# Moving the softmax-shift row transfers from the Activation queue to the SP queue, and reordering Vector and Tensor work in the pipelined decoder step

A Trainium2 kernel in raw Bass, reviewed for correctness before it was run.

## The reference

~~~python
import numpy as np
import jax
import jax.numpy as jnp
def _softmax(x, axis=-1):
    return jax.nn.softmax(x, axis=axis)
def _gelu(x):
    return jax.nn.gelu(x, approximate=True)
def _silu(x):
    return jax.nn.silu(x)
def _sigmoid(x):
    return jax.nn.sigmoid(x)
def _layernorm(x, axis=-1, eps=1e-05):
    m = jnp.mean(x, axis=axis, keepdims=True)
    v = jnp.var(x, axis=axis, keepdims=True)
    return (x - m) / jnp.sqrt(v + eps)
def _scatter_add(tgt, idx, src, axis=0):
    return tgt.at[idx].add(src)
def _segment_sum(src, seg, n):
    return jax.ops.segment_sum(src, seg, n)
kernel_name = 'mk_decoder_preln_d1_seqx_r8_f086fe'
def setup_inputs(seed: int=0):
    np.random.seed(seed)
    _w = jnp.asarray
    def _rec_inputs():
        import jax
        import jax.numpy as jnp
        _rk = jax.random.key(seed)
        x = -0.0005847 + 1 * jax.random.normal(jax.random.fold_in(_rk, 1), (64, 128, 128), jnp.float32)
        _lenS = 128 - jax.random.randint(jax.random.fold_in(_rk, 7), (64,), 0, max(1, 128 // 4) + 1, jnp.int32)
        _lenS2 = 77 - jax.random.randint(jax.random.fold_in(_rk, 8), (64,), 0, max(1, 77 // 4) + 1, jnp.int32)
        _ctx_1024P = jax.random.normal(jax.random.fold_in(_rk, 11), (64, 16, 128), jnp.float32)
        _ctx_1024c = jax.random.dirichlet(jax.random.fold_in(_rk, 511), 0.3 * jnp.ones((16,), jnp.float32), (64, 77))
        _ctx_1024t = jnp.einsum('bsk,bkd->bsd', _ctx_1024c, _ctx_1024P)
        _ctx_1024t = _ctx_1024t * jax.lax.rsqrt(jnp.mean(jnp.square(_ctx_1024t)) + 1e-12) * 0.953939
        ctx_1024 = 2.81802e-05 + 1.00001 * (_ctx_1024t + 0.3 * jax.random.normal(jax.random.fold_in(_rk, 611), (64, 77, 128), jnp.float32))
        _validS = jnp.arange(128)[None, :] < _lenS[:, None]
        _validS2 = jnp.arange(77)[None, :] < _lenS2[:, None]
        _causal = jnp.tril(jnp.ones((128, 128), dtype=bool))
        mask_BxS2_ik1 = jnp.where(jnp.broadcast_to(_validS2[:, :], (64, 77)), 1, 0).astype(jnp.int32)
        return (x, ctx_1024, mask_BxS2_ik1)
    x, ctx_1024, mask_BxS2_ik1 = _rec_inputs()
    def _L0_attn_setup():
        import jax, jax.numpy as jnp
        import numpy as np
        B, L, D_IN, D_OUT, H, WIN = (1, 256, 128, 128, 16, 64)
        D_H = D_OUT // H
        key = jax.random.key(seed)
        ks = jax.random.split(key, 5)
        s = 0.02
        return {'x': jax.random.normal(ks[0], (B, L, D_IN), dtype=jnp.float32), 'Wq': jax.random.normal(ks[1], (D_IN, D_OUT), dtype=jnp.float32) * s, 'Wk': jax.random.normal(ks[2], (D_IN, D_OUT), dtype=jnp.float32) * s, 'Wv': jax.random.normal(ks[3], (D_IN, D_OUT), dtype=jnp.float32) * s, 'Wo': jax.random.normal(ks[4], (D_OUT, D_IN), dtype=jnp.float32) * s}
    _L0_attn_all = _L0_attn_setup()
    _L0_attn_in = {k: v for k, v in _L0_attn_all.items() if k in ('Wq', 'Wk', 'Wv', 'Wo')}
    del _L0_attn_all
    def _L0_xattn_setup():
        import jax, jax.numpy as jnp
        import numpy as np
        DIM = 128
        NUM_HEADS = 16
        HEAD_DIM = DIM // NUM_HEADS
        SCALE = HEAD_DIM ** (-0.5)
        def _split_heads(x):
            B, L, _ = x.shape
            return x.reshape(B, L, NUM_HEADS, HEAD_DIM).transpose(0, 2, 1, 3)
        key = jax.random.key(seed)
        ks = jax.random.split(key, 12)
        B, Q, S = (4, 900, 512)
        inp = {'query_vectors': jax.random.normal(ks[0], (B, Q, DIM), jnp.float32), 'key_input_flatten': jax.random.normal(ks[1], (B, S, DIM), jnp.float32), 'value_input_flatten': jax.random.normal(ks[2], (B, S, DIM), jnp.float32), 'attention_mask': jax.random.randint(ks[3], (B, S), 0, 2, jnp.int32), 'Wq': jax.random.normal(ks[4], (DIM, DIM), jnp.float32) * 0.02, 'bq': jnp.zeros((DIM,), jnp.float32), 'Wk': jax.random.normal(ks[5], (DIM, DIM), jnp.float32) * 0.02, 'bk': jnp.zeros((DIM,), jnp.float32), 'Wv': jax.random.normal(ks[6], (DIM, DIM), jnp.float32) * 0.02, 'bv': jnp.zeros((DIM,), jnp.float32), 'Wo': jax.random.normal(ks[7], (DIM, DIM), jnp.float32) * 0.02, 'bo': jnp.zeros((DIM,), jnp.float32)}
        return inp
    _L0_xattn_all = _L0_xattn_setup()
    _L0_xattn_in = {k: v for k, v in _L0_xattn_all.items() if k in ('Wq', 'bq', 'Wk', 'bk', 'Wv', 'bv', 'Wo', 'bo')}
    del _L0_xattn_all
    def _L0_ffn_setup():
        import jax, jax.numpy as jnp
        import numpy as np
        DIM = 128
        def _reference_tuple_inner(x, W_r, W_k, W_v, mu_r, mu_k):
            B, T, C = x.shape
            x_prev = jnp.concatenate([jnp.zeros((B, 1, C), x.dtype), x[:, :-1, :]], axis=1)
            xr = mu_r * x + (1.0 - mu_r) * x_prev
            xk = mu_k * x + (1.0 - mu_k) * x_prev
            r = jax.nn.sigmoid(jnp.einsum('btc,dc->btd', xr, W_r))
            k = jnp.einsum('btc,dc->btd', xk, W_k)
            k_act = jnp.square(jax.nn.relu(k))
            out = r * jnp.einsum('btc,dc->btd', k_act, W_v)
            new_state = x[:, -1, :]
            return (out, new_state)
        key = jax.random.key(seed)
        ks = jax.random.split(key, 6)
        B, T, C = (8, 256, DIM)
        x = jax.random.normal(ks[0], (B, T, C), dtype=jnp.float32)
        s = 1.0 / np.sqrt(C)
        W_r = jax.random.uniform(ks[1], (C, C), jnp.float32, -s, s)
        W_k = jax.random.uniform(ks[2], (C, C), jnp.float32, -s, s)
        W_v = jax.random.uniform(ks[3], (C, C), jnp.float32, -s, s)
        mu_r = jax.random.uniform(ks[4], (C,), jnp.float32)
        mu_k = jax.random.uniform(ks[5], (C,), jnp.float32)
        return {'x': x, 'W_r': W_r, 'W_k': W_k, 'W_v': W_v, 'mu_r': mu_r, 'mu_k': mu_k}
    _L0_ffn_all = _L0_ffn_setup()
    _L0_ffn_in = {k: v for k, v in _L0_ffn_all.items() if k in ('W_r', 'W_k', 'W_v', 'mu_r', 'mu_k')}
    del _L0_ffn_all
    return {'x': x, 'ctx_1024': ctx_1024, 'mask_BxS2_ik1': mask_BxS2_ik1, 'L0_attn_Wq': _L0_attn_in['Wq'], 'L0_attn_Wk': _L0_attn_in['Wk'], 'L0_attn_Wv': _L0_attn_in['Wv'], 'L0_attn_Wo': _L0_attn_in['Wo'], 'L0_xattn_Wq': _L0_xattn_in['Wq'], 'L0_xattn_bq': _L0_xattn_in['bq'], 'L0_xattn_Wk': _L0_xattn_in['Wk'], 'L0_xattn_bk': _L0_xattn_in['bk'], 'L0_xattn_Wv': _L0_xattn_in['Wv'], 'L0_xattn_bv': _L0_xattn_in['bv'], 'L0_xattn_Wo': _L0_xattn_in['Wo'], 'L0_xattn_bo': _L0_xattn_in['bo'], 'L0_ffn_W_r': _L0_ffn_in['W_r'], 'L0_ffn_W_k': _L0_ffn_in['W_k'], 'L0_ffn_W_v': _L0_ffn_in['W_v'], 'L0_ffn_mu_r': _L0_ffn_in['mu_r'], 'L0_ffn_mu_k': _L0_ffn_in['mu_k']}
def reference(x, ctx_1024, mask_BxS2_ik1, L0_attn_Wq, L0_attn_Wk, L0_attn_Wv, L0_attn_Wo, L0_xattn_Wq, L0_xattn_bq, L0_xattn_Wk, L0_xattn_bk, L0_xattn_Wv, L0_xattn_bv, L0_xattn_Wo, L0_xattn_bo, L0_ffn_W_r, L0_ffn_W_k, L0_ffn_W_v, L0_ffn_mu_r, L0_ffn_mu_k):
    import jax
    import jax.numpy as jnp
    def _L0_attn_ref(x, Wq, Wk, Wv, Wo):
        import jax, jax.numpy as jnp
        import numpy as np
        B, L, D_IN, D_OUT, H, WIN = (1, 256, 128, 128, 16, 64)
        D_H = D_OUT // H
        Bx, Lx, _ = x.shape
        W = min(WIN, Lx)
        scale = D_H ** (-0.5)
        def split_heads(t):
            return t.reshape(Bx, Lx, H, D_H).transpose(0, 2, 1, 3)
        q = split_heads(x @ Wq)
        k = split_heads(x @ Wk)
        v = split_heads(x @ Wv)
        offsets = jnp.arange(W) - (W - 1)
        idx = jnp.arange(Lx)[:, None] + offsets[None, :]
        invalid = idx < 0
        idx = jnp.clip(idx, 0, Lx - 1)
        k_win = jnp.take(k, idx, axis=2)
        v_win = jnp.take(v, idx, axis=2)
        scores = jnp.einsum('bhld,bhlwd->bhlw', q, k_win) * scale
        scores = jnp.where(invalid[None, None, :, :], -jnp.inf, scores)
        attn = jax.nn.softmax(scores, axis=-1)
        ctx = jnp.einsum('bhlw,bhlwd->bhld', attn, v_win)
        ctx = ctx.transpose(0, 2, 1, 3).reshape(Bx, Lx, D_OUT)
        return ctx @ Wo
    def _L0_xattn_ref(query_vectors, key_input_flatten, value_input_flatten, attention_mask, Wq, bq, Wk, bk, Wv, bv, Wo, bo):
        import jax, jax.numpy as jnp
        import numpy as np
        DIM = 128
        NUM_HEADS = 16
        HEAD_DIM = DIM // NUM_HEADS
        SCALE = HEAD_DIM ** (-0.5)
        def _split_heads(x):
            B, L, _ = x.shape
            return x.reshape(B, L, NUM_HEADS, HEAD_DIM).transpose(0, 2, 1, 3)
        B, Q, D = query_vectors.shape
        q = _split_heads(query_vectors @ Wq.T + bq) * SCALE
        k = _split_heads(key_input_flatten @ Wk.T + bk)
        v = _split_heads(value_input_flatten @ Wv.T + bv)
        scores = jnp.einsum('bhqd,bhsd->bhqs', q, k)
        scores = scores + attention_mask.astype(scores.dtype)[:, None, None, :] * -100.0
        probs = jax.nn.softmax(scores, axis=-1)
        ctx = jnp.einsum('bhqs,bhsd->bhqd', probs, v)
        ctx = ctx.transpose(0, 2, 1, 3).reshape(B, Q, D)
        return ctx @ Wo.T + bo
    def _L0_ffn_ref(x, W_r, W_k, W_v, mu_r, mu_k):
        import jax, jax.numpy as jnp
        import numpy as np
        DIM = 128
        def _reference_tuple_inner(x, W_r, W_k, W_v, mu_r, mu_k):
            B, T, C = x.shape
            x_prev = jnp.concatenate([jnp.zeros((B, 1, C), x.dtype), x[:, :-1, :]], axis=1)
            xr = mu_r * x + (1.0 - mu_r) * x_prev
            xk = mu_k * x + (1.0 - mu_k) * x_prev
            r = jax.nn.sigmoid(jnp.einsum('btc,dc->btd', xr, W_r))
            k = jnp.einsum('btc,dc->btd', xk, W_k)
            k_act = jnp.square(jax.nn.relu(k))
            out = r * jnp.einsum('btc,dc->btd', k_act, W_v)
            new_state = x[:, -1, :]
            return (out, new_state)
        return _reference_tuple_inner(x, W_r, W_k, W_v, mu_r, mu_k)[0]
    x = x + _L0_attn_ref(_layernorm(x, axis=-1), L0_attn_Wq, L0_attn_Wk, L0_attn_Wv, L0_attn_Wo)
    x = x + _L0_xattn_ref(_layernorm(x, axis=-1), ctx_1024, ctx_1024, mask_BxS2_ik1, L0_xattn_Wq, L0_xattn_bq, L0_xattn_Wk, L0_xattn_bk, L0_xattn_Wv, L0_xattn_bv, L0_xattn_Wo, L0_xattn_bo)
    x = x + _L0_ffn_ref(_layernorm(x, axis=-1), L0_ffn_W_r, L0_ffn_W_k, L0_ffn_W_v, L0_ffn_mu_r, L0_ffn_mu_k)
    return x
_drawn_inputs = setup_inputs
def setup_inputs(seed=0):
    import zlib
    import numpy as np
    out = dict(_drawn_inputs(seed))
    spreads = {'L0_xattn_bq': (0.0, 0.8),
     'L0_xattn_bk': (0.0, 0.8),
     'L0_xattn_bv': (0.0, 0.343),
     'L0_xattn_bo': (0.0, 0.1)}
    factors = {'L0_attn_Wq': 8.0,
     'L0_attn_Wk': 8.0,
     'L0_attn_Wv': 5.227,
     'L0_attn_Wo': 5.173,
     'L0_xattn_Wq': 8.0,
     'L0_xattn_Wk': 8.0,
     'L0_ffn_W_r': 3.171,
     'L0_ffn_mu_r': 6.277}
    for name, (base, spread) in spreads.items():
        noise = np.random.default_rng([zlib.crc32(name.encode()), seed]).standard_normal(out[name].shape)
        drawn = base * np.exp(spread * noise) if base else spread * noise
        out[name] = jnp.asarray(drawn.astype(out[name].dtype))
    for name, factor in factors.items():
        out[name] = (out[name] * factor).astype(out[name].dtype)
    return out
~~~

## The kernel before

This version passed the check below.

Parts that the change does not touch are left out, as marked.

~~~python
from contextlib import ExitStack
import concourse.bass as bass
from concourse import mybir
F32 = mybir.dt.float32
BF16 = mybir.dt.bfloat16
I32 = mybir.dt.int32
ALU = mybir.AluOpType
ACT = mybir.ActivationFunctionType
AX_X = mybir.AxisListType.X
P = 128
BATCH, T, D = 64, 128, 128
TC = 77
H, DH = 16, 8
G = H // 2
QB = 4
NQ = BATCH // QB
NT, NC = QB * T, QB * TC
WIN = 64
HALF = T // 2
SCALE = float(DH) ** -0.5
EPS = 1e-5
MASKED = -1e30
MASK_WEIGHT = -100.0
QPART = (0, 1, 2, 0, 1, 0)
KPART = (0, 0, 0, 1, 1, 2)
NSTACK = 2 * len(QPART) * DH
SHIFT_SELF = NSTACK
BIAS_CROSS = NSTACK
SHIFT_CROSS = NSTACK + 3
ST_SLOT = (0, 1, 0, 1, 0, 0, 0, 0)
def decoder_layer(nc, x, ctx, mask, wq, wk, wv, wo, cwq, cbq, cwk, cbk, cwv, cbv, cwo, cbo,
# ... lines 32 to 35 left out
    def scratch(name, shape):
        return nc.dram_tensor(name, shape, BF16).ap()
# ... lines 38 to 43 left out
    with ExitStack() as stack:
        def sb(name, shape, dt=F32):
            return stack.enter_context(nc.sbuf_tensor(name, shape, dt))
        def sem(name):
            return stack.enter_context(nc.semaphore(name))
# ... lines 49 to 121 left out
        score = [stack.enter_context(nc.psum_tensor(f"score{n}", [P, 1024], F32)) for n in range(2)]
        sums = [stack.enter_context(nc.psum_tensor(f"sums{n}", [P, 4, T], F32)) for n in range(2)]
        proj = [stack.enter_context(nc.psum_tensor(f"proj{n}", [P, 512], F32)) for n in range(2)]
# ... lines 125 to 242 left out
        def _(sp):
            for n, w in enumerate((wq, wk, wv, wo, cwq, cwk, cwv, cwo, fwr, fwk, fwv)):
                sp.dma_start(w_raw[:, n, :], w).then_inc(w_in, 16)
            for n, b in enumerate((cbq, cbk, cbv)):
                sp.dma_start(bias_rows[:, n, :], b.rearrange("(o d) -> o d", o=1)).then_inc(small_in, 16)
            for n, m in enumerate((mu_r, mu_k)):
                sp.dma_start(mu[:, n:n + 1], m.rearrange("(d o) -> d o", o=1)).then_inc(small_in, 16)
            sp.dma_start(cbo_wide[:, :], cbo.partition_broadcast(P)).then_inc(small_in, 16)
            sp.dma_start(mask_in[:, :], mask.rearrange("(n b) s -> n (b s)", b=QB)).then_inc(mask_loaded, 16)
            sp.wait_ge(zeros_made, 4)
            for r in range(4):
                sp.dma_start(cq_stack[BIAS_CROSS:BIAS_CROSS + 3, r // 2, 4 * (r % 2):4 * (r % 2) + 4]
                             .rearrange("p g b q -> p (g b q)"),
                             ck_stack[BIAS_CROSS:BIAS_CROSS + 3]
# ... lines 257 to 272 left out
            def store_key_rows(parts, scr, stored):
                for a in range(2):
                    for c, part in enumerate(KPART):
                        if part == 0 and c or part == 1 and KPART[c - 1] == 1:
                            continue
                        n = KPART.count(part)
                        sp.dma_start(scr[a, c:c + n].rearrange("c d g t -> (d g) c t"),
                                     parts[HALF * a:HALF * a + HALF, part:part + 1, :]
                                     .to_broadcast([HALF, n, parts.shape[2]])).then_inc(stored, 16)
            def stack_keys(scr, dst, stacked):
# ... lines 283 to 286 left out
            def step(s, tail, back, body, head):
                t, u, n = s - 2, s - 1, s + 1
                if head:
                    if body:
                        sp.wait_ge(ln_out[0], QB * n)
                        sp.wait_ge(x_kept, n)
                    sp.dma_start(x_in[:, :, :], x_quads[n] if isinstance(s, int) else x_quads[1:][s])\
                        .then_inc(x_loaded, 16)
                if body:
                    if later(s):
                        sp.wait_ge(ctxT_made, s)
                    sp.dma_start(ctx_in[:, :, :], ctx_quads[s]).then_inc(ctx_loaded, 16)
                if tail:
                    sp.wait_ge(y_ready, t + 1)
                    sp.dma_start(out_quads[t], y_out[:, :, :]).then_inc(y_stored, 16)
                if head:
                    sp.wait_ge(q_lo, n + 1)
                    store_parts(q_parts[:, :, :], q_scr, q_stored)
                    sp.wait_ge(k_lo, n + 1)
                    store_key_rows(k_parts[:, :, :], k_scr, k_stored)
                    if body:
                        sp.wait_ge(sT_made, 8 * s + 8)
                    else:
                        sp.wait_ge(zeros_made, 4)
                    sp.wait_ge(q_stored, 32 * n + 32)
                    stack_queries(q_scr, q_stack[:, :, :, :, :], q_stacked)
                    sp.wait_ge(k_stored, 96 * n + 96)
                    stack_keys(k_scr, k_stack[:, :, :, :], k_stacked)
                if body:
                    sp.wait_ge(ck_lo, s + 1)
                    store_key_rows(ck_parts[:, :, :], ck_scr, ck_stored)
                    sp.wait_ge(cq_lo, s + 1)
                    store_parts(cq_parts[:, :, :], cq_scr, cq_stored)
                    if back:
                        sp.wait_ge(csT_made, 8 * u + 8)
                    else:
                        sp.wait_ge(ones_rows, 64)
                        sp.wait_ge(bias_stored, 16 * G)
                    sp.dma_start(ck_stack[BIAS_CROSS:BIAS_CROSS + 3].rearrange("p g b k -> p (g b k)"),
                                 bias_quads[s]).then_inc(cbias_in, 16)
                    sp.wait_ge(ck_stored, 96 * s + 96)
                    stack_keys(ck_scr, ck_stack[:, :, :, :], ck_stacked)
                    sp.wait_ge(cq_stored, 32 * s + 32)
                    stack_queries(cq_scr, cq_stack[:, :, :, :, :], cq_stacked)
            schedule(sp, step)
            sp.wait_ge(y_stored, 16 * NQ)
        @block.gpsimd
        def _(pool):
# ... lines 335 to 351 left out
            def low_part(parts, rest, left, mid, lo, stored, count, q):
# ... lines 353 to 356 left out
                nc.gpsimd.tensor_tensor(parts[:, 2, :], rest[:, :], parts[:, 1, :], ALU.subtract)\
                    .then_inc(lo, 1)
            def step(s, tail, back, body, head):
                t, u, n = s - 2, s - 1, s + 1
                if head:
                    rstd_of(0, n)
                if tail:
# ... lines 364 to 374 left out
                if body:
                    rstd_of(1, s)
                if head:
                    low_part(q_parts, q_rest, q_left, q_mid, q_lo, q_stored, 32, n)
                    low_part(k_parts, k_rest, k_left, k_mid, k_lo, k_stored, 96, n)
# ... lines 380 to 394 left out
        def _(act):
            act.wait_ge(w_turned, 2)
            for n in (CQ, CK, CV, CO, FR, FK, FV):
# ... lines 398 to 402 left out
                else:
                    nc.scalar.activation(wT[:, n, :], src, ACT.Copy, scale=0.5 if n == FV else 1.0)\
                        .then_inc(w_ready, 1)
            def high_part(parts, src, made, stored, count, hi, q, bias=None):
                act.wait_ge(made, q + 1)
                if later(q):
                    act.wait_ge(stored, count * q)
                if bias is None:
                    nc.scalar.activation(parts[:, 0, :], src, ACT.Copy).then_inc(hi, 1)
                else:
                    nc.scalar.activation(parts[:, 0, :], src, ACT.Identity, bias=bias).then_inc(hi, 1)
            def mid_part(parts, rest, left, mid, q):
                act.wait_ge(left, q + 1)
                nc.scalar.activation(parts[:, 1, :], rest[:, :], ACT.Copy).then_inc(mid, 1)
            def step(s, tail, back, body, head):
                t, u, n = s - 2, s - 1, s + 1
                def exp_self(k):
                    act.wait_ge(sT_made, 8 * s + k + 1)
                    if k >= 2:
                        act.wait_ge(pv_done, 8 * s + k - 1)
                    elif later(s):
                        act.wait_ge(pv_done, 8 * s)
                    nc.scalar.activation(probs[:, k % 2].rearrange("p g a q -> p (g a q)"),
                                         score[ST_SLOT[k]][:, :], ACT.Exp).then_inc(exp_done, 1)
                def exp_cross(k):
                    act.wait_ge(csT_made, 8 * u + k + 1)
                    if k >= 2:
                        act.wait_ge(cpv_done, 8 * u + k - 1)
                    elif later(u):
                        act.wait_ge(cpv_done, 8 * u)
                    nc.scalar.activation(cprobs[0:TC, k % 2].rearrange("p g a q -> p (g a q)"),
                                         score[k % 2][0:TC, :], ACT.Exp).then_inc(cexp_done, 1)
                if body:
                    for k in range(3):
# ... lines 437 to 461 left out
                if body:
                    exp_self(6)
                    exp_self(7)
                if back:
                    act.wait_ge(cmaxT_made, u + 1)
                    if later(u):
                        act.wait_ge(cmax_mid_ready, u)
                        act.wait_ge(cshift_in, 64 * u)
                    nc.scalar.activation(cmax_f[:, :], proj[1][0:2 * G * QB, 0:T], ACT.Copy)\
                        .then_inc(cmax_f_ready, 1)
                    act.wait_ge(cmax_f_ready, u + 1)
                    nc.scalar.activation(cmax_hi[:, :], cmax_f[:, :], ACT.Copy).then_inc(cmax_hi_ready, 1)
                    act.wait_ge(cmax_hi_ready, u + 1)
                    for a in range(2):
                        act.dma_start(cq_stack[SHIFT_CROSS + 2 * a:SHIFT_CROSS + 2 * a + 1, a]
                                      .rearrange("o g b q -> o (g b) q"),
                                      cmax_hi[32 * a:32 * a + 32, :]).then_inc(cshift_in, 16)
                    act.wait_ge(cmax_mid_ready, u + 1)
                    for a in range(2):
                        act.dma_start(cq_stack[SHIFT_CROSS + 2 * a + 1:SHIFT_CROSS + 2 * a + 2, a]
                                      .rearrange("o g b q -> o (g b) q"),
                                      cmax_mid[32 * a:32 * a + 32, :]).then_inc(cshift_in, 16)
                if head:
                    act.wait_ge(xnT_made, n + 1)
                    if later(n):
                        act.wait_ge(v_made, n)
                    nc.scalar.activation(xnT[:, :], proj[1][:, :], ACT.Copy).then_inc(xnT_ready, 1)
                    act.wait_ge(x_loaded, 16 * n + 16)
                    if body:
                        act.wait_ge(x1_ready, s + 1)
                    nc.scalar.activation(x_res[:, :, :], x_in[:, :, :], ACT.Copy).then_inc(x_kept, 1)
                    high_part(q_parts, proj[0][:, :], q_made, q_stored, 32, q_hi, n)
                    high_part(k_parts, proj[1][:, :], k_made, k_stored, 96, k_hi, n)
                    mid_part(q_parts, q_rest, q_left, q_mid, n)
# ... lines 496 to 520 left out
                if head:
                    act.wait_ge(maxT_made, n + 1)
                    if later(n):
                        act.wait_ge(max_mid_ready, n)
                        act.wait_ge(shift_in, 64 * n)
                    for i in range(2):
                        nc.scalar.activation(max_f[:, :, HALF * i:HALF * i + HALF],
                                             proj[0][32 * i:32 * i + 32, 0:T]
                                             .rearrange("p (a q) -> p a q", a=2), ACT.Copy)\
                            .then_inc(max_f_ready, 1)
                    act.wait_ge(max_f_ready, 2 * n + 2)
                    nc.scalar.activation(max_hi[:, :, :], max_f[:, :, :], ACT.Copy).then_inc(max_hi_ready, 1)
                    act.wait_ge(max_hi_ready, n + 1)
                    for a in range(2):
                        act.dma_start(q_stack[SHIFT_SELF + 2 * a:SHIFT_SELF + 2 * a + 1, a]
                                      .rearrange("o g b q -> o (g b) q"),
                                      max_hi[:, a, :]).then_inc(shift_in, 16)
                    act.wait_ge(max_mid_ready, n + 1)
                    for a in range(2):
                        act.dma_start(q_stack[SHIFT_SELF + 2 * a + 1:SHIFT_SELF + 2 * a + 2, a]
                                      .rearrange("o g b q -> o (g b) q"),
                                      max_mid[:, a, :]).then_inc(shift_in, 16)
                if back:
                    exp_cross(7)
            act.wait_ge(bias_ready, 3)
            schedule(act, step)
        @block.vector
        def _(dve):
            nc.vector.memset(q_stack[:, :, :, :, :], 0.0).then_inc(zeros_made, 1)
            nc.vector.memset(cq_stack[:, :, :, :, :], 0.0).then_inc(zeros_made, 1)
            nc.vector.memset(k_stack[:, :, :, :], 1.0).then_inc(zeros_made, 1)
            nc.vector.memset(ck_stack[:, :, :, :], 1.0).then_inc(zeros_made, 1)
            nc.vector.memset(v_heads[:, :, :, :], 0.0).then_inc(consts_made, 1)
            nc.vector.memset(cv_heads[:, :, :, :], 0.0).then_inc(consts_made, 1)
# ... lines 555 to 609 left out
            dve.wait_ge(setup_dve, 10)
            def moments_of(n, src, q):
                for b in range(QB):
                    nc.vector.bn_stats(stats[n][:, b, :], src[:, b, :]).then_inc(ln_stats[n], 1)
                dve.wait_ge(ln_stats[n], QB * q + QB)
                if later(q):
# ... lines 616 to 627 left out
                nc.vector.tensor_tensor(var_eps[n][:, :], mo[:, 4], mo[:, 5], ALU.add).then_inc(ln_moments[n], 1)
            def norm_of(n, src, q, turned):
                dve.wait_ge(ln_rstd[n], q + 1)
                if later(q):
                    dve.wait_ge(turned, q)
                for b in range(QB):
                    nc.vector.tensor_scalar(xn[n][:, b, :], src[:, b, :], moments[n][:, 3, b:b + 1],
                                            rstd[n][:, b:b + 1], ALU.subtract, ALU.mult).then_inc(ln_out[n], 1)
            def rest_of(src, parts, rest, hi, lo, left, q, bias=None):
                dve.wait_ge(hi, q + 1)
                if later(q):
                    dve.wait_ge(lo, q)
                if bias is None:
                    nc.vector.tensor_tensor(rest[:, :], src, parts[:, 0, :], ALU.subtract).then_inc(left, 1)
                else:
                    nc.vector.scalar_tensor_tensor(out=rest[:, :], in0=src, scalar=bias, in1=parts[:, 0, :],
                                                   op0=ALU.add, op1=ALU.subtract).then_inc(left, 1)
            def spread(values, src, rows, made, pv, ready, q):
                dve.wait_ge(made, q + 1)
                if later(q):
# ... lines 648 to 652 left out
            def normalize(b, q, pv, inv, inv_ready, att, ready, used):
                dve.wait_ge(pv, 8 * q + 2 * b + 2)
                if b >= 2:
                    dve.wait_ge(ready, 4 * q + b - 1)
                elif later(q):
                    dve.wait_ge(ready, 4 * q)
                nc.vector.reciprocal(inv[:, b % 2, :], sums[b % 2][:, 1, :]).then_inc(inv_ready, 1)
                dve.wait_ge(inv_ready, 4 * q + b + 1)
                if later(q) and b == 0:
                    dve.wait_ge(used, q)
                nc.vector.tensor_tensor(att[:, b, :], sums[b % 2][:, 0, :], inv[:, b % 2, :], ALU.mult)\
                    .then_inc(ready, 1)
            def step(s, tail, back, body, head):
                t, u, n = s - 2, s - 1, s + 1
                def max_self(k):
                    dve.wait_ge(s_made, 6 * n + k + 1)
                    if k == 0 and later(n):
                        dve.wait_ge(maxT_made, n)
                    bb, kind = 2 * (k // 3), k % 3
# ... lines 672 to 675 left out
                    else:
                        nc.vector.tensor_reduce(neg_max[:, 0, :, bb:bb + 2].rearrange("p g b -> p b g"),
                                                score[k % 2][:, :].rearrange("p (b g k) -> p b g k", b=2, g=G),
                                                AX_X, ALU.max, negate=True).then_inc(max_taken, 1)
                def max_cross(k):
                    b, a = k // 2, k % 2
                    dve.wait_ge(cs_made, 8 * u + k + 1)
                    if k == 0 and later(u):
                        dve.wait_ge(cmaxT_made, u)
                    src = score[1][:, :].rearrange("p (n c) -> p n c", n=2)[:, :, 0:4 * TC]\
                        .rearrange("p n (i k) -> p n i k", k=TC)
                    nc.vector.tensor_reduce(cneg_max[:, a, :, b].rearrange("p (n i) -> p n i", n=2), src,
                                            AX_X, ALU.max, negate=True).then_inc(cmax_taken, 1)
                def normalize_self(b):
# ... lines 690 to 692 left out
                if body:
                    normalize_self(0)
                if head:
                    dve.wait_ge(x_loaded, 16 * n + 16)
                    moments_of(0, x_in, n)
                if tail:
                    dve.wait_ge(mix_part, 2 * t + 2)
                    if later(t):
                        dve.wait_ge(fk_made, t)
                        dve.wait_ge(fr_made, t)
                    for m in (1, 0):
                        nc.vector.scalar_tensor_tensor(out=mixed[:, m],
                                                       in0=proj[0][:, :].rearrange("p (b t) -> p b t", b=QB),
                                                       scalar=mu[:, m:m + 1], in1=mix_a[:, m],
                                                       op0=ALU.mult, op1=ALU.add).then_inc(mix_ready, 1)
                if body:
                    normalize_self(1)
                if back:
                    for k in range(4):
                        max_cross(k)
                if body:
                    normalize_self(2)
                if back:
                    max_cross(4)
                if tail:
                    dve.wait_ge(gate_tanh_ready, t + 1)
                    dve.wait_ge(fv_made, t + 1)
                    if later(t):
                        dve.wait_ge(y_ready, t)
                    nc.vector.scalar_tensor_tensor(out=y_gated[:, :], in0=gate_tanh[:, :], scalar=1.0,
                                                   in1=proj[0][:, :], op0=ALU.add, op1=ALU.mult)\
                        .then_inc(y_gated_ready, 1)
                if back:
                    max_cross(5)
                    max_cross(6)
                if head:
                    norm_of(0, x_in, n, xnT_made)
                if back:
                    max_cross(7)
                if body:
                    normalize_self(3)
                if back:
                    dve.wait_ge(cmax_hi_ready, u + 1)
                    nc.vector.tensor_tensor(cmax_mid[:, :], cmax_f[:, :], cmax_hi[:, :], ALU.subtract)\
                        .then_inc(cmax_mid_ready, 1)
                if body:
                    dve.wait_ge(o_made, s + 1)
                    if later(s):
                        dve.wait_ge(x1b_ready, s)
                        dve.wait_ge(ln_out[1], QB * s)
# ... lines 743 to 746 left out
                    moments_of(1, x1, s)
                if head:
                    rest_of(proj[0][:, :], q_parts, q_rest, q_hi, q_lo, q_left, n)
                    rest_of(proj[1][:, :], k_parts, k_rest, k_hi, k_lo, k_left, n)
                if body:
                    norm_of(1, x1, s, xcT_made)
                if head:
                    spread(v_heads, proj[0], P, v_made, pv_done, v_ready, n)
                if back:
                    normalize_cross(0)
                    normalize_cross(1)
                if body:
                    rest_of(proj[1][:, 0:NC], ck_parts, ck_rest, ck_hi, ck_lo, ck_left, s, bias_cols[:, 1:2])
                    rest_of(proj[0][:, :], cq_parts, cq_rest, cq_hi, cq_lo, cq_left, s, bias_cols[:, 0:1])
                if head:
                    max_self(0)
                if back:
                    normalize_cross(2)
                if head:
                    for k in range(1, 6):
                        max_self(k)
                    dve.wait_ge(max_hi_ready, n + 1)
                    nc.vector.tensor_tensor(max_mid[:, :, :], max_f[:, :, :], max_hi[:, :, :], ALU.subtract)\
                        .then_inc(max_mid_ready, 1)
                if back:
                    normalize_cross(3)
                    dve.wait_ge(co_made, u + 1)
                    dve.wait_ge(x1b_ready, u + 1)
                    if later(u):
                        dve.wait_ge(y_ready, u)
                        dve.wait_ge(ln_out[2], QB * u)
                    nc.vector.tensor_tensor(x2[:, :, :], proj[1][:, :].rearrange("p (b d) -> p b d", b=QB),
                                            x1b[:, :, :], ALU.add).then_inc(x2_ready, 1)
                    dve.wait_ge(x2_ready, u + 1)
                    moments_of(2, x2, u)
                if body:
                    spread(cv_heads, proj[0], TC, cv_made, cpv_done, cv_ready, s)
                if back:
                    norm_of(2, x2, u, xeT_made)
            def v_diag(heads, b, rows):
                flat = heads[0:rows, b].rearrange("p (g i) c -> p g (i c)", i=4)
# ... lines 788 to 792 left out
        def _(pe):
# ... lines 794 to 810 left out
            pe.wait_ge(setup_dve, 8)
            def turn(dst, src, rows):
                for b in range(QB):
                    last = nc.tensor.transpose(dst[:, rows * b:rows * b + rows], src[0:rows, b, :],
                                               ident[0:rows, 0:rows])
                return last
            def score_max_self(k):
                bb, kind = 2 * (k // 3), k % 3
                dst = score[k % 2]
                if kind < 2:
# ... lines 821 to 824 left out
                    for g in range(G):
                        for a in range(2):
                            last = nc.tensor.matmul(dst[HALF * a:HALF * a + HALF, T * g:T * g + T],
                                                    q_stack[0:NSTACK, a, g, b, HALF:T],
                                                    k_stack[0:NSTACK, g, b, :], start=False, stop=(g % 4 == 3))
                else:
                    for n in range(2):
                        nc.tensor.matmul(dst[:, 512 * n:512 * n + 512], pick_lo[:, :, :], band_lo[:, :, :],
                                         start=True, stop=False)
                        for g in range(G):
                            c = 512 * n + HALF * g
                            for a in range(2):
                                last = nc.tensor.matmul(dst[HALF * a:HALF * a + HALF, c:c + HALF],
                                                        q_stack[0:NSTACK, a, g, bb + n, 0:HALF],
                                                        k_stack[0:NSTACK, g, bb + n, 0:HALF],
                                                        start=False, stop=(g == G - 1))
                last.then_inc(s_made, 1)
            def attend(k, probs_in, values, ready, ready_value, done):
# ... lines 843 to 845 left out
                for a in range(2):
                    for g in range(4):
                        nc.tensor.matmul(dst[32 * g:32 * g + 32, 0, :], values[:, b, 4 * g + 2 * j + a, :],
                                         probs_in[:, k % 2, g, a, :], start=(j == 0 and a == 0),
                                         stop=(j == 1 and a == 1), tile_position=(0, 32 * g),
                                         skip_group_check=True)
                for a in range(2):
                    for g in range(4):
                        last = nc.tensor.matmul(dst[32 * g:32 * g + 32, 1, :], head_ones[:, 2 * j + a, :],
                                                probs_in[:, k % 2, g, a, :], start=False,
                                                stop=(j == 1 and a == 1), tile_position=(0, 32 * g),
                                                skip_group_check=True)
                last.then_inc(done, 1)
            def project_out(att, w, ready, q, dst, made):
                for b in range(QB):
                    pe.wait_ge(ready, QB * q + b + 1)
                    last = nc.tensor.matmul(dst[:, D * b:D * b + D], att[:, b, :], wT[:, w, :],
                                            start=True, stop=True)
                last.then_inc(made, 1)
            def step(s, tail, back, body, head):
                t, u, n = s - 2, s - 1, s + 1
                def self_slot(k):
                    if k == 0:
                        pe.wait_ge(q_stacked, 96 * n + 96)
                        pe.wait_ge(k_stacked, 32 * n + 32)
                    if k >= 2:
                        pe.wait_ge(max_taken, 6 * n + k - 1)
                    score_max_self(k)
                def cross_slot(k):
                    b, a = k // 2, k % 2
                    if k == 0:
                        pe.wait_ge(cq_stacked, 96 * u + 96)
                        pe.wait_ge(ck_stacked, 32 * u + 32)
                        pe.wait_ge(cbias_in, 16 * u + 16)
                    else:
                        pe.wait_ge(cmax_taken, 8 * u + k)
                    for g in range(G):
                        c = 512 * (g // 4) + TC * (g % 4)
                        last = nc.tensor.matmul(score[1][:, c:c + TC], cq_stack[0:SHIFT_CROSS, a, g, b, :],
                                                ck_stack[0:SHIFT_CROSS, g, b, :], start=True, stop=True)
                    last.then_inc(cs_made, 1)
                def self_scores(k):
                    b, j = k // 2, k % 2
                    dst = score[ST_SLOT[k]]
                    if 2 <= k < 5:
                        pe.wait_ge(exp_done, 8 * s + k - 1)
                    elif k >= 5:
                        pe.wait_ge(exp_done, 8 * s + k)
                    for m in range(2):
                        nc.tensor.matmul(dst[:, 512 * m:512 * m + 512], band[:, 0, :], ident_bf[:, :, :],
                                         start=True, stop=False)
                    for i in range(4):
                        g = 2 * i + j
                        last = nc.tensor.matmul(dst[:, 256 * i:256 * i + 256], k_stack[:, g, b, :],
                                                q_stack[:, :, g, b, :], start=False, stop=(i % 2 == 1))
                    last.then_inc(sT_made, 1)
                def attend_self(k):
                    if k >= 4 and k % 2 == 0:
                        pe.wait_ge(att_ready, 4 * s + k // 2 - 1)
                    attend(k, probs, v_heads, exp_done, 8 * s + k + 1, pv_done)
                def cross_scores(k):
                    b, j = k // 2, k % 2
                    if 2 <= k < 6:
                        pe.wait_ge(cexp_done, 8 * u + k - 1)
                    elif k >= 6 and head:
                        pe.wait_ge(max_taken, 6 * n + k - 1)
                    elif k >= 6:
                        pe.wait_ge(cexp_done, 8 * u + k - 1)
                    for i in range(4):
                        g = 2 * i + j
                        last = nc.tensor.matmul(score[k % 2][0:TC, 256 * i:256 * i + 256], ck_stack[:, g, b, :],
                                                cq_stack[:, :, g, b, :], start=True, stop=True)
                    last.then_inc(csT_made, 1)
                def attend_cross(k):
                    if k >= 4 and k % 2 == 0:
                        pe.wait_ge(catt_ready, 4 * u + k // 2 - 1)
                    attend(k, cprobs, cv_heads, cexp_done, 8 * u + k + 1, cpv_done)
                def mix_turn():
                    pe.wait_ge(ln_out[2], QB * t + QB)
                    if back:
                        pe.wait_ge(cv_ready, QB * s)
                    else:
                        pe.wait_ge(y_gated_ready, t)
# ... lines 929 to 946 left out
                if body:
                    pe.wait_ge(shift_in, 64 * s + 64)
                    self_scores(0)
                    self_scores(1)
# ... lines 951 to 988 left out
                if body:
                    if tail:
                        pe.wait_ge(y_gated_ready, t + 1)
                    elif back:
                        pe.wait_ge(cv_ready, QB * s)
                    else:
                        pe.wait_ge(max_f_ready, 2)
                    project_out(attT, SO, att_ready, s, proj[0], o_made)
                if head:
                    pe.wait_ge(ln_out[0], QB * n + QB)
                    if back:
                        pe.wait_ge(cmax_f_ready, u + 1)
                    elif body:
                        pe.wait_ge(k_left, n)
                    turn(proj[1], xn[0], T).then_inc(xnT_made, 1)
                    pe.wait_ge(xnT_ready, n + 1)
                    if body:
                        pe.wait_ge(x1_ready, s + 1)
                    nc.tensor.matmul(proj[0][:, :], wT[:, SQ, :], xnT[:, :], start=True, stop=True)\
                        .then_inc(q_made, 1)
                    nc.tensor.matmul(proj[1][:, :], wT[:, SK, :], xnT[:, :], start=True, stop=True)\
                        .then_inc(k_made, 1)
                    pe.wait_ge(q_left, n + 1)
                    for b in range(QB):
                        last = nc.tensor.matmul(proj[0][:, D * b:D * b + D], xnT[:, T * b:T * b + T], wT[:, SV, :],
                                                start=True, stop=True)
                    last.then_inc(v_made, 1)
                if back:
                    pe.wait_ge(cshift_in, 64 * u + 64)
                    pe.wait_ge(cv_ready, QB * u + QB)
                    cross_scores(0)
                    cross_scores(1)
                    attend_cross(0)
                    cross_scores(2)
                    attend_cross(1)
                    cross_scores(3)
                if body:
                    pe.wait_ge(ctx_loaded, 16 * s + 16)
                    if head:
                        pe.wait_ge(k_left, n + 1)
                    else:
                        pe.wait_ge(cmax_f_ready, u + 1)
                    turn(proj[1], ctx_in, TC).then_inc(ctxT_made, 1)
                if back:
                    attend_cross(2)
                    cross_scores(4)
                if body:
                    pe.wait_ge(ln_out[1], QB * s + QB)
                    pe.wait_ge(x1_ready, s + 1)
                    if head:
                        pe.wait_ge(v_ready, QB * n + QB)
                    turn(proj[0], xn[1], T).then_inc(xcT_made, 1)
                if back:
                    attend_cross(3)
                    cross_scores(5)
                if body:
                    pe.wait_ge(ctxT_ready, s + 1)
                    nc.tensor.matmul(proj[1][:, 0:NC], wT[:, CK, :], ctxT[:, :], start=True, stop=True)\
                        .then_inc(ck_made, 1)
                if back:
                    attend_cross(4)
                if body:
                    pe.wait_ge(xcT_ready, s + 1)
                    nc.tensor.matmul(proj[0][:, :], wT[:, CQ, :], xcT[:, :], start=True, stop=True)\
                        .then_inc(cq_made, 1)
                if head:
                    self_slot(0)
                if back:
                    attend_cross(5)
                if head:
                    for k in range(1, 6):
                        self_slot(k)
                if back:
                    cross_scores(6)
                if head:
                    pe.wait_ge(max_taken, 6 * n + 6)
                    if body:
                        pe.wait_ge(cq_left, s + 1)
                    else:
                        pe.wait_ge(v_ready, QB)
                    nc.tensor.transpose(proj[0][:, 0:T], neg_max[:, :, :, :], ident[:, :]).then_inc(maxT_made, 1)
                if back:
                    cross_scores(7)
                    attend_cross(6)
                if body:
                    pe.wait_ge(cq_left, s + 1)
                    if head:
                        pe.wait_ge(max_f_ready, 2 * n + 2)
                    for b in range(QB):
# ... lines 1078 to 1080 left out
                if back:
                    attend_cross(7)
                    if body:
                        pe.wait_ge(ck_left, s + 1)
# ... lines 1085 to 1088 left out
_INS = ['x', 'ctx_1024', 'mask_BxS2_ik1', 'L0_attn_Wq', 'L0_attn_Wk', 'L0_attn_Wv', 'L0_attn_Wo',
        'L0_xattn_Wq', 'L0_xattn_bq', 'L0_xattn_Wk', 'L0_xattn_bk', 'L0_xattn_Wv', 'L0_xattn_bv',
        'L0_xattn_Wo', 'L0_xattn_bo', 'L0_ffn_W_r', 'L0_ffn_W_k', 'L0_ffn_W_v', 'L0_ffn_mu_r', 'L0_ffn_mu_k']
_OUTS = [((BATCH, T, D), 'float32')]
def kernel(**inputs):
# ... lines 1094 to 1099 left out
    for name in _INS:
        a = _np.ascontiguousarray(inputs[name])
        arrays[f"in_{name}_dram"] = a
        args.append(nc.dram_tensor(f"in_{name}_dram", a.shape, _mybir.dt.from_np(a.dtype), kind="ExternalInput").ap())
    for i, (shape, dtype) in enumerate(_OUTS):
        dt = _mybir.dt.from_np(_np.dtype(dtype))
        args.append(nc.dram_tensor(f"out_{i}_dram", shape, dt, kind="ExternalOutput").ap())
# ... lines 1107 to 1111 left out
~~~

## The change

The change takes the eight small DMAs per step that place the row-max shifts into `cq_stack` and `q_stack` off the Activation queue. The SP queue issues them instead, so ScalarE no longer stalls on VectorE's low-part subtraction between its exponentials. VectorE normalises the next quad earlier and runs its six self-attention maxima in one block. TensorE issues the first two cross-score groups before the V projection and the six self slots back to back, with one added wait that protects `score[1]`.

~~~diff
--- before.py
+++ after.py
@@ -298,8 +298,16 @@
                     sp.dma_start(ctx_in[:, :, :], ctx_quads[s]).then_inc(ctx_loaded, 16)
                 if tail:
                     sp.wait_ge(y_ready, t + 1)
                     sp.dma_start(out_quads[t], y_out[:, :, :]).then_inc(y_stored, 16)
+                if back:
+                    sp.wait_ge(cmax_mid_ready, u + 1)
+                    sp.wait_ge(cmax_hi_ready, u + 1)
+                    for a in range(2):
+                        for part, src in enumerate((cmax_hi, cmax_mid)):
+                            r = SHIFT_CROSS + 2 * a + part
+                            sp.dma_start(cq_stack[r:r + 1, a].rearrange("o g b q -> o (g b) q"),
+                                         src[32 * a:32 * a + 32, :]).then_inc(cshift_in, 16)
                 if head:
                     sp.wait_ge(q_lo, n + 1)
                     store_parts(q_parts[:, :, :], q_scr, q_stored)
                     sp.wait_ge(k_lo, n + 1)
@@ -316,8 +324,17 @@
                     sp.wait_ge(ck_lo, s + 1)
                     store_key_rows(ck_parts[:, :, :], ck_scr, ck_stored)
                     sp.wait_ge(cq_lo, s + 1)
                     store_parts(cq_parts[:, :, :], cq_scr, cq_stored)
+                if head:
+                    sp.wait_ge(max_mid_ready, n + 1)
+                    sp.wait_ge(max_hi_ready, n + 1)
+                    for a in range(2):
+                        for part, src in enumerate((max_hi, max_mid)):
+                            r = SHIFT_SELF + 2 * a + part
+                            sp.dma_start(q_stack[r:r + 1, a].rearrange("o g b q -> o (g b) q"),
+                                         src[:, a, :]).then_inc(shift_in, 16)
+                if body:
                     if back:
                         sp.wait_ge(csT_made, 8 * u + 8)
                     else:
                         sp.wait_ge(ones_rows, 64)
@@ -470,18 +487,8 @@
                     nc.scalar.activation(cmax_f[:, :], proj[1][0:2 * G * QB, 0:T], ACT.Copy)\
                         .then_inc(cmax_f_ready, 1)
                     act.wait_ge(cmax_f_ready, u + 1)
                     nc.scalar.activation(cmax_hi[:, :], cmax_f[:, :], ACT.Copy).then_inc(cmax_hi_ready, 1)
-                    act.wait_ge(cmax_hi_ready, u + 1)
-                    for a in range(2):
-                        act.dma_start(cq_stack[SHIFT_CROSS + 2 * a:SHIFT_CROSS + 2 * a + 1, a]
-                                      .rearrange("o g b q -> o (g b) q"),
-                                      cmax_hi[32 * a:32 * a + 32, :]).then_inc(cshift_in, 16)
-                    act.wait_ge(cmax_mid_ready, u + 1)
-                    for a in range(2):
-                        act.dma_start(cq_stack[SHIFT_CROSS + 2 * a + 1:SHIFT_CROSS + 2 * a + 2, a]
-                                      .rearrange("o g b q -> o (g b) q"),
-                                      cmax_mid[32 * a:32 * a + 32, :]).then_inc(cshift_in, 16)
                 if head:
                     act.wait_ge(xnT_made, n + 1)
                     if later(n):
                         act.wait_ge(v_made, n)
@@ -529,18 +536,8 @@
                                              .rearrange("p (a q) -> p a q", a=2), ACT.Copy)\
                             .then_inc(max_f_ready, 1)
                     act.wait_ge(max_f_ready, 2 * n + 2)
                     nc.scalar.activation(max_hi[:, :, :], max_f[:, :, :], ACT.Copy).then_inc(max_hi_ready, 1)
-                    act.wait_ge(max_hi_ready, n + 1)
-                    for a in range(2):
-                        act.dma_start(q_stack[SHIFT_SELF + 2 * a:SHIFT_SELF + 2 * a + 1, a]
-                                      .rearrange("o g b q -> o (g b) q"),
-                                      max_hi[:, a, :]).then_inc(shift_in, 16)
-                    act.wait_ge(max_mid_ready, n + 1)
-                    for a in range(2):
-                        act.dma_start(q_stack[SHIFT_SELF + 2 * a + 1:SHIFT_SELF + 2 * a + 2, a]
-                                      .rearrange("o g b q -> o (g b) q"),
-                                      max_mid[:, a, :]).then_inc(shift_in, 16)
                 if back:
                     exp_cross(7)
             act.wait_ge(bias_ready, 3)
             schedule(act, step)
@@ -707,10 +704,15 @@
                                                        op0=ALU.mult, op1=ALU.add).then_inc(mix_ready, 1)
                 if body:
                     normalize_self(1)
                 if back:
-                    for k in range(4):
-                        max_cross(k)
+                    max_cross(0)
+                    max_cross(1)
+                if head:
+                    norm_of(0, x_in, n, xnT_made)
+                if back:
+                    max_cross(2)
+                    max_cross(3)
                 if body:
                     normalize_self(2)
                 if back:
                     max_cross(4)
@@ -724,11 +726,8 @@
                         .then_inc(y_gated_ready, 1)
                 if back:
                     max_cross(5)
                     max_cross(6)
-                if head:
-                    norm_of(0, x_in, n, xnT_made)
-                if back:
                     max_cross(7)
                 if body:
                     normalize_self(3)
                 if back:
@@ -758,14 +757,13 @@
                 if body:
                     rest_of(proj[1][:, 0:NC], ck_parts, ck_rest, ck_hi, ck_lo, ck_left, s, bias_cols[:, 1:2])
                     rest_of(proj[0][:, :], cq_parts, cq_rest, cq_hi, cq_lo, cq_left, s, bias_cols[:, 0:1])
                 if head:
-                    max_self(0)
+                    for k in range(6):
+                        max_self(k)
                 if back:
                     normalize_cross(2)
                 if head:
-                    for k in range(1, 6):
-                        max_self(k)
                     dve.wait_ge(max_hi_ready, n + 1)
                     nc.vector.tensor_tensor(max_mid[:, :, :], max_f[:, :, :], max_hi[:, :, :], ALU.subtract)\
                         .then_inc(max_mid_ready, 1)
                 if back:
@@ -869,8 +867,10 @@
                         pe.wait_ge(q_stacked, 96 * n + 96)
                         pe.wait_ge(k_stacked, 32 * n + 32)
                     if k >= 2:
                         pe.wait_ge(max_taken, 6 * n + k - 1)
+                    elif k == 1 and back:
+                        pe.wait_ge(cexp_done, 8 * u + 6)
                     score_max_self(k)
                 def cross_slot(k):
                     b, a = k // 2, k % 2
                     if k == 0:
@@ -1007,18 +1007,20 @@
                     nc.tensor.matmul(proj[0][:, :], wT[:, SQ, :], xnT[:, :], start=True, stop=True)\
                         .then_inc(q_made, 1)
                     nc.tensor.matmul(proj[1][:, :], wT[:, SK, :], xnT[:, :], start=True, stop=True)\
                         .then_inc(k_made, 1)
+                if back:
+                    pe.wait_ge(cshift_in, 64 * u + 64)
+                    pe.wait_ge(cv_ready, QB * u + QB)
+                    cross_scores(0)
+                    cross_scores(1)
+                if head:
                     pe.wait_ge(q_left, n + 1)
                     for b in range(QB):
                         last = nc.tensor.matmul(proj[0][:, D * b:D * b + D], xnT[:, T * b:T * b + T], wT[:, SV, :],
                                                 start=True, stop=True)
                     last.then_inc(v_made, 1)
                 if back:
-                    pe.wait_ge(cshift_in, 64 * u + 64)
-                    pe.wait_ge(cv_ready, QB * u + QB)
-                    cross_scores(0)
-                    cross_scores(1)
                     attend_cross(0)
                     cross_scores(2)
                     attend_cross(1)
                     cross_scores(3)
@@ -1051,16 +1053,13 @@
                     pe.wait_ge(xcT_ready, s + 1)
                     nc.tensor.matmul(proj[0][:, :], wT[:, CQ, :], xcT[:, :], start=True, stop=True)\
                         .then_inc(cq_made, 1)
                 if head:
-                    self_slot(0)
-                if back:
+                    for k in range(6):
+                        self_slot(k)
+                if back:
+                    cross_scores(6)
                     attend_cross(5)
-                if head:
-                    for k in range(1, 6):
-                        self_slot(k)
-                if back:
-                    cross_scores(6)
                 if head:
                     pe.wait_ge(max_taken, 6 * n + 6)
                     if body:
                         pe.wait_ge(cq_left, s + 1)
~~~

## The check

The check is the build for the chip, then a run in the instruction-level simulator with its race detector on. The run must end, and the outputs must be finite and agree with the reference within bounds. The ways it can end:

A. it passes
B. a data race: two accesses to the same memory (SBUF, PSUM or DRAM) that nothing orders, a PSUM bank conflict among them
C. a semaphore race: a wait that different increments can meet, or an increment or clear that is not ordered with a wait and can change what the wait sees
D. deadlock or hang: instructions wait on each other for ever, whether the build finds the cycle, the simulator stops, or the run times out
E. NaN or inf turns up in an output or on the way
F. wrong values: finite, but they differ from the reference by more than the check allows
G. a read of memory that was never written or still holds another tile's data, or an access out of bounds
H. the build refuses the kernel: no space, an operand or instruction that the hardware rules do not allow, or a check of the builder such as low-precision accumulation
I. the chip stops the program with an error

## The review, before the run

**Shift DMAs, addresses.** The old rows were `SHIFT + 2*a` for the high part and `SHIFT + 2*a + 1` for the middle part. The new `r = SHIFT_CROSS + 2 * a + part`, with part 0 the high tile, gives the same rows, sources and shapes. Four DMAs add 64 per quad, so `64*u+64` and `64*s+64` still mean that all have landed.

**Shift DMAs, read side.** SP waits on both `cmax_hi_ready` and `cmax_mid_ready` at `u+1`, and on the self pair at `n+1`. For reuse, ACT still waits `cshift_in, 64 * u` and `cmax_mid_ready, u` before rewriting `cmax_f` and `cmax_hi`. DVE rewrites `cmax_mid` only after the next `cmax_hi_ready`, so it is ordered through ACT. The self tiles follow the same pattern.

**Shift DMAs, write side.** `cq_stack` rows 99–102 were last read by `cross_scores` of quad u-1. SP waited `csT_made, 8 * u + 8` for that quad one step earlier, before restacking. `q_stack` rows 96–99 were last read by `self_scores` of quad s, and SP waits `sT_made, 8 * s + 8` earlier in the same step. The slot matmuls read rows below 99 and below 96, so they do not overlap the shift rows.

**Removed ACT waits.** Something else might have relied on ACT knowing DVE's progress. After the cross part, the `x_res` copy waits `x1_ready`, `mid_part` waits `q_left`, and `exp_cross` follows `csT_made`, which PE raises after `cshift_in`. After the self part only `exp_cross(7)` remains, with its own `csT_made` and `cpv_done` waits. The next step's `exp_self` inherits the order through `shift_in` and `sT_made`.

**SP deadlock.** The cross shift sits behind `y_ready, t + 1`. That value comes from the tail work, whose last DVE part follows `max_cross(4)`, and none of it needs `cross_scores(0)`. The self shift sits behind `ck_lo` and `cq_lo`. PE needs `shift_in` only in the next step, so nothing that produces those values waits on it. The following `csT_made` wait is met by `cross_scores(7)`, which needs maxima but no later SP work.

**`score` banks.** Early `cross_scores(0)` and `(1)` overwrite both score tensors.
- With a body, `attend_self(7)` waited `exp_done` 8s+8, which closes the self exponentials.
- `cshift_in` implies that all cross maxima were taken.
- The drain steps without a head already ran this order.

`self_slot(0)` overwrites `score[0]` after `attend_cross(4)` waited `cexp_done` 8u+5. `self_slot(1)` overwrites `score[1]`. Moving `attend_cross(5)` removed its protection, and the new `cexp_done, 8 * u + 6` restores it exactly, since exp 5 is the sixth increment. `cross_scores(6)` waits `max_taken` 6n+5, after the last read of `score[0]` by `max_self(4)`.

**PE against DVE.** DVE runs maxima 0–5, then `normalize_cross(2)`, which needs `cpv_done` 8u+6. `attend_cross(5)` now follows `cross_scores(6)`, which needs only 6n+5, so there is no cycle. `exp_cross(6)` needs `cpv_done` 8u+5, which `attend_cross(4)` gives. `exp_cross(7)` needs 8u+6, met by `attend_cross(5)` before `cross_scores(7)`. `attend_cross(6)` needs `catt_ready` 4u+2, met before the maxima.

**Open accumulation in `sums[0]`.** Calls 4 and 5 form one group. The matmuls now between them write only the score banks and `proj[0]`, so no start flag clears that group's bits.

**Early `norm_of(0)`.** It waits `ln_rstd[0]`, which Pool computes first in its step from moments that DVE produced earlier. It also waits `xnT_made` n, from the previous step. PE's turn still waits `ln_out[0]` and `cmax_f_ready`.

**Prologue and drain.** In the head-only step `back` is false, so `self_slot(1)` adds no wait. At s=0 no cross shift is issued. At s=16 only the cross shift runs.

**Numerics** are unchanged; no operand or sum order differs.

The least trusted place is the block of `self_slot` calls before `attend_cross(5)`, together with the ACT ordering that is not shown. ACT's order is unchanged there, and the old code made the same `cexp_done` wait at that point.

Chances: A 87, B 5, C 1, D 4, E 0.5, F 1, G 0.5, H 1, I 0.

Forecast: A.

## The result

The version passed the check.

## An earlier try

An earlier version of this change failed with a data race:

~~~text
PsumBankConflict: PSUM bank conflict (core 0): PE WRITE(score1) and the earlier Activation READ(score1) both use PSUM bank 2, partitions 0-31, and nothing orders them: the earlier instruction is Activation instruction #63 and engine PE is only synchronized with Activation instructions through #62. Two engines may not access one 2048-byte PSUM bank within the same 32-partition quadrant at the same time, reads included and whether or not their bytes overlap (here partitions 0-76 on Activation and 0-127 on PE): the bank is one single-ported RAM per partition and the hardware does not arbitrate. On trn2 the NEFF runs to completion and NRT reports TRAINIUM_NC_ERROR_TYPE_PSUM_COLLISION (NRT_EXEC_COMPLETED_WITH_ERR, code 1004), a colliding read can return corrupted data and a colliding Activation or DVE write is mostly dropped; measured for every pairing of a PE write, an Activation read or write and a DVE read or write in one block, clean across quadrants and across banks. Order the two with a semaphore wait, or put them on different banks. (neuron-cc's scheduler fences such pairs, in a pass concourse does not run; Tile serializes the accesses to each PSUM bank.)
[cut]
~~~

From that version to this one:

~~~diff
--- before.py
+++ after.py
@@ -862,18 +862,20 @@
                 last.then_inc(made, 1)
             def step(s, tail, back, body, head):
                 t, u, n = s - 2, s - 1, s + 1
                 def self_slot(k):
                     if k == 0:
                         pe.wait_ge(q_stacked, 96 * n + 96)
                         pe.wait_ge(k_stacked, 32 * n + 32)
                     if k >= 2:
                         pe.wait_ge(max_taken, 6 * n + k - 1)
+                    elif k == 1 and back:
+                        pe.wait_ge(cexp_done, 8 * u + 6)
                     score_max_self(k)
                 def cross_slot(k):
                     b, a = k // 2, k % 2
                     if k == 0:
                         pe.wait_ge(cq_stacked, 96 * u + 96)
                         pe.wait_ge(ck_stacked, 32 * u + 32)
                         pe.wait_ge(cbias_in, 16 * u + 16)
                     else:
                         pe.wait_ge(cmax_taken, 8 * u + k)
~~~

## Which parts matter

Each of these was run through the same check:

- the change without its part at lines 302 to 320 (from `if head:`) of the kernel before: deadlocked ("DeadlockException: Deadlock detected! / simulate(): machine quiescent with 48 timeline(s) still parked — deadlock: /   core 0 I-111: parked on SemWait { wait: SyncWait { sync_type: semaphore, id: 137, ant_name: Some("q_lo"), wait_mode: sem_ge_imm, wait_value: Some(2), wait_reg: None }, receive_overhead_ns: 0 }")
- the change without its part at lines 474 to 542 (from `act.wait_ge(cmax_hi_ready, u + 1)`) of the kernel before: failed with a data race ("RaceCondition: Single-core race (core 0) / WRITE(q_stack) without proper synchronization with prior op WRITE(q_stack) that updates shift_in to 16, but this WRITE only waited on shift_in >= 0. Both are SDMA packets (numbered per (queue, engine) ring, over the whole run, in the order their producers registered them): prior is packets on HWDGE queue of Activation (qActDynamicHW) engines 0,1,2,3,4,5,6,7,8,9,10,11,12,13,14,15 (#0 on engine 0); current is packets on HWDGE queue of SP (qSPDynamicHW) engines 0,1,2,3,4,5,6,7,8,9,10,11,12,13,14,15 (#47 on engine 0")
- the change without its part at lines 873 to 1011 (from `score_max_self(k)`) of the kernel before: deadlocked ("DeadlockException: Deadlock detected! / simulate(): machine quiescent with 46 timeline(s) still parked — deadlock: /   core 0 I-1555: parked on SemWait { wait: SyncWait { sync_type: semaphore, id: 195, ant_name: Some("cpv_done"), wait_mode: sem_ge_imm, wait_value: Some(2), wait_reg: None }, receive_overhead_ns: 7 }")

## Why

**The re-used `score[1]` bank.** The earlier try decides this place. Old PE order ran `self_slot(0)`, then `attend_cross(5)`, then `self_slot(1)`. `attend_cross(5)` passes `8 * u + k + 1`, which is 8u+6, as its `cexp_done` value, so it held PE until the sixth cross exponential had read `score[1]`. The new order issues all six self slots first.

Without a replacement wait, the tool reported a PE write of `score1` on partitions 0-127 against an Activation read on partitions 0-76. A 77-row read matches `score[k % 2][0:TC, :]` in `exp_cross`, and the write matches the 128-row matmuls of `score_max_self`. The detector found PE synchronized through instruction #62 and not #63, exactly one short. #62 is the `xcT` copy, which PE had waited for with `xcT_ready`; `attend_cross(4)`, whose value is 8u+5, had covered only `exp_cross(4)` before it.

The only difference to the passing version is `pe.wait_ge(cexp_done, 8 * u + 6)`, under `elif k == 1 and back`. A target of 8u+5 would repeat what `attend_cross(4)` already gives and leave the same conflict (not run). The wait closes no cycle: `exp_cross(5)` needs `csT_made` 8u+6 from `cross_scores(5)` and `cpv_done` 8u+4 from `attend_cross(3)`, and both precede the self slots on PE.

**The other score slots.** `self_slot(0)` follows `attend_cross(4)`. Slots 2 to 5 wait `max_taken, 6 * n + k - 1`. `cross_scores(6)` waits 6n+5 when there is a head, and `cexp_done` 8u+5 otherwise, which is after the last reader of `score[0]` either way.

**One issuer for the shift rows.** Four DMAs of 16 make the 64 per quad that PE waits for. With the ACT copies kept, the run failed on two unordered writes of `q_stack`, one on each queue. With the SP copies left out, it deadlocked with a wait on `q_lo` 2. That is SP's `n + 1` with n=1, in step 0. In that step PE's `pe.wait_ge(shift_in, 64 * s + 64)`, here 64, stands before the `q_made` matmul from which `q_lo` descends. No DMA was left to raise `shift_in`, so SP waits behind PE and PE waits for nothing that will come.

**Where SP issues them.** The cross rows go out before `sp.wait_ge(ck_lo, s + 1)`. On PE the `cshift_in` wait precedes the `ck_made` matmul. Had SP waited for `ck_lo` first, it would wait on work behind PE's `cshift_in` wait, while PE waited for DMAs behind SP's wait: a cycle (not run). The self rows may stand after `cq_lo`, because PE needs `shift_in` only in the next step.

**Early cross scores.** The third left-out run dropped the new calls of `cross_scores(0)` and `(1)` together with the new wait, while their old place stayed deleted. `attend_cross(0)` then waits for `cexp_done` 1, `exp_cross(0)` waits for `csT_made` 1, and the next call that raises it, `cross_scores(2)`, stands after `attend_cross(0)` on PE. The reported wait on `cpv_done` 2 is downstream of that. This run says nothing about the new wait by itself.

**What is not settled.** The left-out runs each remove one half of a move, so they show that the halves belong together. No run isolates the earlier `norm_of`, the block of maxima on VectorE, or any gain in time. Parts of the ACT, Pool and PE step bodies are left out, so orders passing through them rest on the pass.

## On a chip

The conflict that the wait removes is one the chip does not arbitrate; the Trainium skill's "PSUM — Partial Sum Buffer" says such a run completes with an error status and may return wrong data. The four shift DMAs share one semaphore, but by the code PE waits for the full 64 and the next quad's DMAs start only after ACT has waited for the previous total, so no partial count is trusted. No run on a chip and no timing is shown.

## The review in hindsight

The forecast was right. The deciding step was "Moving `attend_cross(5)` removed its protection, and the new `cexp_done, 8 * u + 6` restores it exactly, since exp 5 is the sixth increment." The earlier try, where PE was ordered through all but the last Activation instruction it needed, shows that this was a real hazard. Naming the block of `self_slot` calls as the place of least trust was well aimed.

The treatment of `SP deadlock` reached the right result for the right reason on the self rows: PE needs `shift_in` only in the next step. For the cross rows it checked what stands before them on SP, but did not state that they must precede the `ck_lo` wait.

One small gap: for `cross_scores(6)`, which now runs before `attend_cross(5)`, only the branch with a head was worked out. The drain branch, `pe.wait_ge(cexp_done, 8 * u + k - 1)`, gives 8u+5 and is safe, but it deserved a line.

## What to carry to other kernels

When a call is moved in one engine's stream, list the waits inside it and ask which later instructions had been relying on them; each of those must still be ordered after the same count, by a wait that stands before it. In a PSUM bank that two engines share, a wait short by one increment can leave a conflict, so count to the other engine's last access. When DMAs move to another queue, remove the old issue, keep the total per trip, and check that nothing the new queue waits for beforehand stands behind the consumer's wait.
